# A change to a kernel

A Trainium2 kernel in Tile for eight cores. Each change is traced through the code before it is run; then its result is given, and at the end why.

## The inputs

From the reference program:

~~~python
kernel_name = 'mk_hybrid_d1_jaxref_r8_39ab5f'
~~~

The reference program's inputs, by name, type and shape, before any split over the cores:

~~~text
L0_attn_a_content: bfloat16 [4, 1024, 128]
L0_attn_a_Wq: bfloat16 [128, 128]
L0_attn_a_Wk: bfloat16 [128, 128]
L0_attn_a_Wv: bfloat16 [128, 128]
L0_attn_b_w_qkv: bfloat16 [384, 128]
L0_attn_b_w_out: bfloat16 [128, 128]
L0_attn_b_b_out: bfloat16 [128]
L0_ffn_router_w: bfloat16 [128, 8]
L0_ffn_expert_bias: bfloat16 [8]
L0_ffn_w1: bfloat16 [8, 128, 128]
L0_ffn_w2: bfloat16 [8, 128, 128]
L0_ffn_w3: bfloat16 [8, 128, 128]
L0_ffn_sw1: bfloat16 [128, 128]
L0_ffn_sw2: bfloat16 [128, 128]
L0_ffn_sw3: bfloat16 [128, 128]
~~~

## The kernel

This version passes the check below.

~~~python
import numpy as np
import concourse.bass as bass
import concourse.tile as tile
from concourse import mybir
F32 = mybir.dt.float32
BF16 = mybir.dt.bfloat16
I32 = mybir.dt.int32
U32 = mybir.dt.uint32
ALU = mybir.AluOpType
AF = mybir.ActivationFunctionType
AX = mybir.AxisListType
P = 128
H = 16
HD = 8
NE = 8
EPS = 1e-5
SCALE = HD ** -0.5
GROUPS = [list(range(8))]
def input_shard_spec():
    return {}
def _rope_table():
    inv = (1.0 / 10000.0 ** (np.arange(0, HD, 2, dtype=np.float32) / np.float32(HD))).astype(np.float32)
    t = np.arange(1024, dtype=np.float32)
    fr = t[:, None] * inv[None, :]
    c = np.cos(fr).T.astype(np.float32)
    s = np.sin(fr).T.astype(np.float32)
    cc = np.tile(np.concatenate([c, c], axis=0), (H, 1))
    ss = np.tile(np.concatenate([s, s], axis=0), (H, 1))
    return np.ascontiguousarray(np.stack([cc, ss], axis=1).reshape(P, 2, 2, 512).astype(np.float32))
def _size(shape):
    n = 1
    for d in shape[1:]:
        n *= d
    return n
class Ref:
    def __init__(self, tile, chain=(), shape=None):
        self.tile, self.chain, self.shape = tile, chain, shape
    def __getitem__(self, key):
        keys = key if isinstance(key, tuple) else (key,)
        shape = None
        if self.shape is not None:
            shape = []
            for d, k in zip(self.shape, keys + (slice(None),) * (len(self.shape) - len(keys))):
                if isinstance(k, slice):
                    shape.append(len(range(*k.indices(d))))
                elif not isinstance(k, int):
                    shape.append(1)
        return Ref(self.tile, self.chain + (("__getitem__", (key,), {}),), shape)
    def _then(self, name, shape, *a, **k):
        return Ref(self.tile, self.chain + ((name, a, k),), shape)
    def rearrange(self, *a, **k):
        return self._then("rearrange", None, *a, **k)
    def bitcast(self, *a):
        return self._then("bitcast", self.shape, *a)
    def broadcast_to(self, shape):
        return self._then("broadcast_to", list(shape), shape)
    def get(self):
        r = self.tile.real()
        for name, a, k in self.chain:
            r = getattr(r, name)(*a, **k)
        return r
class Lazy:
    def __init__(self, name, make, shape, dtype, slots=None, avail=0.0):
        self.name = name
        self.make, self.shape, self.dtype, self.slots, self.avail = make, list(shape), dtype, slots, avail
        self.obj, self.writers, self.readers, self.left, self.held = None, [], [], 0, False
    def real(self):
        if self.obj is None:
            self.obj = self.make()
        return self.obj
    def __getitem__(self, key):
        return Ref(self, (), self.shape)[key]
class Op:
    __slots__ = ("eng", "emit", "tiles", "cost", "prio", "deps", "end", "avail", "lag", "idx", "waits", "users", "what")
class Recorder:
    CROSS, SAME = 0.19, {"pe": 0.0, "act": 0.05, "dve": 0.13, "pool": 0.1, "sp": 0.1}
    def __init__(self):
        self.ops = []
        self.level = 1
        self.hold = 0.0
    def rec(self, eng, emit, reads, writes, cost, level=None, avail=0.0, lag=0.0):
        op = Op()
        op.what = " ".join(t.name for t in writes) + " <- " + " ".join(t.name for t in reads)
        op.eng, op.emit, op.cost, op.lag, op.idx = eng, emit, cost, lag, len(self.ops)
        op.prio = (self.level if level is None else level, op.idx)
        op.tiles = {id(t): t for t in (*reads, *writes)}.values()
        op.avail = max([avail, self.hold] + [t.avail for t in op.tiles])
        op.end, op.users = None, []
        deps = {}
        for t in reads:
            for w in t.writers:
                deps[w.idx] = w
        for t in writes:
            for o in t.readers:
                deps[o.idx] = o
            for w in t.writers:
                if w.eng != eng:
                    deps[w.idx] = w
        for t in op.tiles:
            t.left += 1
        for t in reads:
            t.readers.append(op)
        for t in writes:
            t.writers.append(op)
        deps.pop(op.idx, None)
        op.deps = list(deps.values())
        op.waits = len(op.deps)
        for d in op.deps:
            d.users.append(op)
        self.ops.append(op)
        return op
    def order(self):
        free = {e: 0.0 for e in self.SAME}
        cand = {e: [] for e in self.SAME}
        slots = {}
        for op in self.ops:
            if not op.waits:
                cand[op.eng].append(op)
            for t in op.tiles:
                if t.slots:
                    slots.setdefault(t.slots[0], [0.0] * t.slots[1])
        done = []
        def earliest(op):
            s = max(free[op.eng], op.avail)
            for d in op.deps:
                s = max(s, d.end + d.lag + (self.SAME[op.eng] if d.eng == op.eng else self.CROSS))
            need = {}
            for t in op.tiles:
                if t.slots and not t.held:
                    need[t.slots[0]] = need.get(t.slots[0], 0) + 1
            for tag, n in need.items():
                if len(slots[tag]) < n:
                    return None
                s = max(s, sorted(slots[tag])[n - 1])
            return s
        while len(done) < len(self.ops):
            best = None
            for e, ops in cand.items():
                starts = [(s, op) for op in ops for s in (earliest(op),) if s is not None]
                if not starts:
                    continue
                m = max(free[e], min(s for s, _ in starts)) + 0.02
                s, op = min(((s, op) for s, op in starts if s <= m), key=lambda x: x[1].prio)
                if best is None or s < best[0]:
                    best = (s, op)
            assert best is not None, "no instruction can go on"
            s, op = best
            cand[op.eng].remove(op)
            op.end = s + op.cost
            free[op.eng] = op.end
            for t in op.tiles:
                if t.slots and not t.held:
                    slots[t.slots[0]].remove(min(slots[t.slots[0]]))
                    t.held = True
                t.left -= 1
                if t.slots and not t.left:
                    slots[t.slots[0]].append(max(o.end for o in (*t.readers, *t.writers)) + self.CROSS)
            for u in op.users:
                u.waits -= 1
                if not u.waits:
                    cand[u.eng].append(u)
            done.append(op)
        self.length = max(o.end for o in done)
        return done
class Engine:
    def __init__(self, rec, name, real, cost):
        self.rec, self.name, self.real, self.cost = rec, name, real, cost
    def __getattr__(self, method):
        def call(level=None, sz=None, cost=None, also=(), **kw):
            writes = [v.tile for k, v in kw.items() if k in ("out", "accum_out") and isinstance(v, Ref)]
            reads = [v.tile for k, v in kw.items() if k not in ("out", "accum_out") and isinstance(v, Ref)]
            if cost is None:
                cost = self.cost(method, kw, sz)
            fn = getattr(self.real, method)
            def emit():
                fn(**{k: v.get() if isinstance(v, Ref) else v for k, v in kw.items()})
            return self.rec.rec(self.name, emit, [*reads, *also], writes, cost, level)
        return call
def _out_size(kw, sz):
    return sz if sz is not None else _size(kw["out"].shape)
def _pe_cost(method, kw, sz):
    ref = kw.get("rhs", kw.get("in_"))
    four = 4 if ref.tile.dtype == F32 else 1
    return 0.02 + four * 0.52e-3 * (sz or _out_size(kw, None))
def _act_cost(method, kw, sz):
    return 0.055 + 0.833e-3 * _out_size(kw, sz) + (0.1 if "accum_out" in kw else 0)
def _dve_cost(method, kw, sz):
    n = P if method == "bn_stats" else _out_size(kw, sz)
    if method == "tensor_reduce":
        n = sz or n
    ptr = any(isinstance(kw.get(k), Ref) for k in ("scalar1", "scalar"))
    fast = method == "tensor_tensor" and n >= 1024 and kw["out"].tile.dtype == BF16 and kw.get("op") == ALU.mult and sz is None
    return 0.07 + n * (0.53e-3 if fast else 1.05e-3) + (0.06 if ptr else 0)
def _pool_cost(method, kw, sz):
    return 0.15 + (1.0e-3 if method in ("affine_select", "memset") else 2.1e-3) * _out_size(kw, sz)
LIMIT = 64.0
def kernel(tc, ins, outs):
    nc = tc.nc
    out = outs[0]
    x_in = ins["L0_attn_a_content"].rearrange("b (h n) d -> b h n d", h=2)
    rtab = nc.inline_tensor(_rope_table())
    htab = nc.inline_tensor(np.repeat((np.arange(8) % 2).astype(np.float32), P).reshape(8, P, 1))
    pid = nc.sync.partition_id()
    batch, half = pid // 2, pid % 2
    vpid = nc.vector.partition_id()
    rec = Recorder()
    pe = Engine(rec, "pe", nc.tensor, _pe_cost)
    act = Engine(rec, "act", nc.scalar, _act_cost)
    vec = Engine(rec, "dve", nc.vector, _dve_cost)
    pool = Engine(rec, "pool", nc.gpsimd, _pool_cost)
    from contextlib import ExitStack
    with tc.sbuf_pool(name="cp", bufs=1) as cp, ExitStack() as st:
        def open_pools(st, s):
            return (st.enter_context(tc.sbuf_pool(name="wk" + s, bufs=3)), st.enter_context(tc.psum_pool(name="psS" + s, bufs=2)),
                    st.enter_context(tc.psum_pool(name="psY" + s, bufs=1)), st.enter_context(tc.psum_pool(name="psH" + s, bufs=3)))
        pools = list(open_pools(st, ""))
        def keep(name, shape, dt, avail=0.0):
            return Lazy(name, lambda: cp.tile(shape, dt, name=name), shape, dt, None, avail)
        def work(name, shape, dt, tag=None, bufs=3):
            tag = tag or name
            return Lazy(name, lambda: pools[0].tile(shape, dt, name=name, tag=tag, bufs=bufs), shape, dt, ("wk" + tag, bufs))
        def hps(shape, dt=F32):
            return Lazy("hps", lambda: pools[3].tile(shape, dt, name="hps", tag="hps"), shape, dt, ("hps", 3))
        def loaded(name, shape, dt, avail):
            t = keep(name, shape, dt, avail)
            return t, t.real()
        xn = []
        wa, wa_ = loaded("wa", [P, 3, P], BF16, 2.6)
        for j, n in ((1, "Wk"), (0, "Wq"), (2, "Wv")):
            nc.scalar.dma_start(out=wa_[:, j, :], in_=ins["L0_attn_a_" + n][:, :])
        for i, (hf, b) in enumerate(((half, 0), (half, 2), (1 - half, 0), (1 - half, 2))):
            t, t_ = loaded(f"xn{i}", [P, 2, P], BF16, 3.5 + 0.35 * i)
            nc.sync.dma_start(out=t_[:], in_=x_in[bass.ds(batch, 1), bass.ds(hf, 1), b * P:(b + 2) * P, :].rearrange("o q (b p) d -> p (o q b) d", p=P))
            xn.append(t)
        flag, flag_ = loaded("flag", [P, 1], F32, 5.5)
        nc.sync.dma_start(out=flag_[:], in_=htab[bass.ds(pid, 1), :, :].rearrange("o p f -> (o p) f"))
        wq_raw, wq_raw_ = loaded("wq_raw", [P, 4, P], BF16, 7.0)
        nc.sync.dma_start(out=wq_raw_[:, 0:3, :], in_=ins["L0_attn_b_w_qkv"].rearrange("(b e) d -> e b d", e=P))
        nc.sync.dma_start(out=wq_raw_[:, 3, :], in_=ins["L0_attn_b_w_out"][:, :])
        rw, rw_ = loaded("rw", [P, NE], BF16, 8.0)
        nc.sync.dma_start(out=rw_[:], in_=ins["L0_ffn_router_w"][:, :])
        ebias, ebias_ = loaded("ebias", [P, NE], F32, 16.0)
        bout, bout_ = loaded("bout", [P, P], F32, 16.0)
        w1, w1_ = loaded("w1", [P, 9, P], BF16, 14.0)
        w3, w3_ = loaded("w3", [P, 9, P], BF16, 14.0)
        w2, w2_ = loaded("w2", [P, 9, P], BF16, 14.0)
        for t_, r, sh in ((w1_, "L0_ffn_w1", "L0_ffn_sw1"), (w3_, "L0_ffn_w3", "L0_ffn_sw3"), (w2_, "L0_ffn_w2", "L0_ffn_sw2")):
            nc.sync.dma_start(out=t_[:, 8, :], in_=ins[sh][:, :])
            nc.sync.dma_start(out=t_[:, 0:8, :], in_=ins[r].rearrange("e d h -> d e h"))
        rope, rope_ = loaded("rope", [P, 2, 2, 512], F32, 18.0)
        nc.sync.dma_start(out=rope_[:, :, 0, :], in_=rtab[:, :, bass.ds(half, 1), :].rearrange("p a o t -> p a (o t)"))
        nc.sync.dma_start(out=rope_[:, :, 1, :], in_=rtab[:, :, bass.ds(1 - half, 1), :].rearrange("p a o t -> p a (o t)"))
        ones = keep("ones", [P, P], BF16)
        ident = keep("ident", [P, P], BF16)
        identf = keep("identf", [P, P], F32)
        hmask = [keep(f"hmask{i}", [P, 4, P], BF16) for i in range(4)]
        iota_e = keep("iota_e", [P, NE], F32)
        hone = keep("hone", [P, H, 1], BF16)
        rwf = keep("rwf", [P, NE], F32)
        rec.level = 0
        rec.rec("pool", lambda: nc.gpsimd.memset(ones.real()[:], 1.0), [], [ones], 0.3)
        pool.affine_select(out=ident[:], in_=ones[:], pattern=[[-1, P]], compare_op=ALU.is_equal, fill=0.0, base=0, channel_multiplier=1)
        pool.affine_select(out=hone[:], in_=ones[:, 0:H].rearrange("p (h o) -> p h o", o=1), pattern=[[-HD, H], [0, 1]], compare_op=ALU.is_ge, fill=0.0, base=0, channel_multiplier=1)
        for i in range(4):
            pool.affine_select(out=hmask[i][:], in_=hone[:, 4 * i:4 * i + 4, :].broadcast_to([P, 4, P]), pattern=[[HD, 4], [0, P]], compare_op=ALU.is_ge,
                               fill=0.0, base=HD - 1 + 4 * HD * i, channel_multiplier=-1)
        blk, blk2 = keep("blk", [P, P], BF16), keep("blk2", [P, P], BF16)
        def new_v(name, n):
            v = keep(name, [P, n, H, HD + 1], BF16)
            rec.rec("pool", lambda: nc.gpsimd.memset(v.real()[:, :, :, HD:HD + 1], 1.0), [], [v], 0.25)
            return v
        va = [new_v(f"va{c}", 2) for c in range(4)]
        rec.rec("pool", lambda: nc.gpsimd.iota(iota_e.real()[:], pattern=[[1, NE]], base=0, channel_multiplier=0, allow_small_or_imprecise_dtypes=True), [], [iota_e], 0.2)
        pool.tensor_copy(out=identf[:], in_=ident[:])
        pool.tensor_copy(out=rwf[:], in_=rw[:])
        rec.rec("pool", lambda: nc.gpsimd.dma_start(out=ebias_[:], in_=ins["L0_ffn_expert_bias"].rearrange("(o e) -> o e", o=1).broadcast_to([P, NE])), [], [], 0.8)
        rec.rec("pool", lambda: nc.gpsimd.dma_start(out=bout_[:], in_=ins["L0_attn_b_b_out"].rearrange("(o e) -> o e", o=1).broadcast_to([P, P])), [], [], 0.8)
        pool.tensor_scalar(out=w2[:], in0=w2[:], scalar1=0.5, scalar2=None, op0=ALU.mult)
        rec.level = 8
        pool.affine_select(out=blk[:].rearrange("p (h d) -> p h d", d=HD), in_=ones[:].rearrange("p (h d) -> p h d", d=HD), pattern=[[-HD, H], [0, HD]], compare_op=ALU.is_ge, fill=0.0, base=0, channel_multiplier=1, sz=P)
        pool.affine_select(out=blk2[:].rearrange("p (h d) -> p h d", d=HD), in_=blk[:].rearrange("p (h d) -> p h d", d=HD), pattern=[[HD, H], [0, HD]], compare_op=ALU.is_ge, fill=0.0, base=HD - 1, channel_multiplier=-1, sz=P)
        rec.level = 1
        def rsqrt(mv, n):
            v, y, t = (work(k, [P, n], F32) for k in ("rs_v", "rs_y", "rs_t"))
            vec.tensor_scalar(out=v[:], in0=mv[:, :, 1], scalar1=EPS, scalar2=256.0, op0=ALU.add, op1=ALU.mult)
            vec.tensor_scalar(out=y[:].bitcast(I32), in0=v[:].bitcast(I32), scalar1=1, scalar2=None, op0=ALU.logical_shift_right)
            vec.tensor_scalar(out=y[:].bitcast(I32), in0=y[:].bitcast(I32), scalar1=-1.0, scalar2=float(0x5F3759DF), op0=ALU.mult, op1=ALU.add)
            for c in (-3.0, -12.0):
                if n == 1:
                    vec.scalar_tensor_tensor(out=t[:], in0=y[:], scalar=y[:, 0:1], in1=v[:], op0=ALU.mult, op1=ALU.mult)
                else:
                    vec.tensor_tensor(out=t[:], in0=y[:], in1=y[:], op=ALU.mult)
                    vec.tensor_tensor(out=t[:], in0=t[:], in1=v[:], op=ALU.mult)
                vec.scalar_tensor_tensor(out=y[:], in0=t[:], scalar=c, in1=y[:], op0=ALU.add, op1=ALU.mult)
            return y
        def stats(blocks):
            n = len(blocks)
            mv = work("mv", [P, n, 2], F32)
            for b, x in enumerate(blocks):
                st6 = work("st6", [P, 6], F32, bufs=6)
                vec.bn_stats(out=st6[:], in_=x)
                vec.bn_aggr(out=mv[:, b, :], in_=st6[:])
            return mv, rsqrt(mv, n)
        def normalize(dst, x, mv, r, b):
            vec.tensor_scalar(out=dst, in0=x, scalar1=mv[:, b, 0:1], scalar2=r[:, b:b + 1], op0=ALU.subtract, op1=ALU.mult)
        def copy(eng, o, i, sz=None):
            if eng == "act":
                act.activation(out=o, in_=i, func=AF.Copy, sz=sz)
            else:
                vec.tensor_copy(out=o, in_=i, sz=sz)
        def normalized_T(dst, blocks, mv, r, b0, eng):
            n = len(blocks)
            pt = hps([P, n, P], BF16)
            for b, x in enumerate(blocks):
                xl = work("xl", [P, P], BF16, bufs=6)
                normalize(xl[:], x, mv, r, b0 + b)
                pe.transpose(out=pt[:, b, :], in_=xl[:], identity=ident[:])
            copy(eng, dst, pt[:].rearrange("p b t -> p (b t)"), n * P)
        big = {("q", a): [] for a in "ab"} | {("k", a): [] for a in "ab"}
        def note(which, t, n):
            m = keep(f"big_{which[0]}{which[1]}{len(big[which])}", [P, 1], F32)
            vec.tensor_reduce(out=m[:], in_=t[:], axis=AX.X, op=ALU.max, apply_absolute_value=True, sz=n, level=7)
            big[which].append(m)
        def bound(a):
            for w in "qk":
                acc, *rest = big[w, a]
                for m in rest:
                    vec.tensor_tensor(out=acc[:], in0=acc[:], in1=m[:], op=ALU.max, level=7)
            prod = keep(f"prod_{a}", [P, 1], BF16)
            vec.tensor_tensor(out=prod[:], in0=big["q", a][0][:], in1=big["k", a][0][:], op=ALU.mult, level=7)
            pb = hps([P, 1])
            pe.matmul(out=pb[:], lhsT=blk2[:], rhs=prod[:], start=True, stop=True, skip_group_check=True, level=7)
            return pb
        def q_masks(name, qsb, n):
            U = 8 // n
            res = []
            for h0 in range(0, H, U):
                qm = keep(f"{name}_{h0}", [P, U, n * P], BF16)
                for i in range(h0 // 4, (h0 + U) // 4):
                    for b in range(n):
                        vec.tensor_tensor(out=qm[:, 4 * i - h0:4 * i - h0 + 4, b * P:(b + 1) * P],
                                          in0=qsb[:, b * P:(b + 1) * P].rearrange("p (o t) -> p o t", o=1).broadcast_to([P, 4, P]),
                                          in1=hmask[i][:], op=ALU.mult, cost=0.335)
                res.append(qm)
            return res
        def mm(o, l, r, start=True, stop=True):
            pe.matmul(out=o, lhsT=l, rhs=r, start=start, stop=stop, skip_group_check=True)
        class YBank:
            def __init__(self, n):
                shape = [P, n, H, HD + 1]
                self.t = Lazy("y", lambda: pools[2].tile(shape, F32, name="y", tag="y"), shape, F32, ("y", 1))
                self.first = True
            def mm(self, b, h, d, l, r):
                nc.tensor.matmul(out=self.t.real()[:, b, h, d], lhsT=l, rhs=r, start=self.first, stop=False, skip_group_check=True)
                self.first = False
        every_d, ones_d, v_d = slice(0, HD + 1), slice(HD, HD + 1), slice(0, HD)
        def attention(yb, qm, n, keys, g0=None):
            nq = n * P
            U = 8 // n
            for kt, ks, vt, vi, kblk in keys:
                for j, h0 in enumerate(range(0, H, U)):
                    s = Lazy("s", lambda: pools[1].tile([P, U, nq], F32, name="s", tag="s"), [P, U, nq], F32, ("s", 2))
                    pt = work("pt", [P, U, nq], BF16, tag="pt", bufs=8)
                    def scores(s=s, kt=kt, ks=ks, q=qm[j]):
                        for u in range(U):
                            nc.tensor.matmul(out=s.real()[:, u, :], lhsT=kt.real()[:, ks], rhs=q.real()[:, u, :], start=True, stop=True, skip_group_check=True)
                    rec.rec("pe", scores, [kt, qm[j]], [s], 0.54, level=0)
                    act.activation(out=pt[:], in_=s[:], func=AF.Exp, scale=SCALE, level=5)
                    diag = g0 is not None and kblk is not None and g0 <= kblk < g0 + n
                    pd = None
                    if diag:
                        pd = work("pd", [P, U, P], BF16, bufs=4)
                        q0 = (kblk - g0) * P
                        pool.affine_select(out=pd[:], in_=pt[:, :, q0:q0 + P], pattern=[[0, U], [1, P]], compare_op=ALU.is_ge,
                                           fill=0.0, base=0, channel_multiplier=-1)
                    def values(pt=pt, pd=pd, vt=vt, vi=vi, kblk=kblk, h0=h0):
                        V, p_ = vt.real(), pt.real()
                        for u in range(U):
                            h = h0 + u
                            for qb in range(n):
                                l = p_[:, u, qb * P:(qb + 1) * P]
                                if g0 is None or kblk is None or kblk < g0 + qb:
                                    yb.mm(qb, h, every_d, l, V[:, vi, h, :])
                                else:
                                    yb.mm(qb, h, ones_d, l, V[:, vi, h, HD:HD + 1])
                                    if kblk == g0 + qb:
                                        yb.mm(qb, h, v_d, pd.real()[:, u, :], V[:, vi, h, 0:HD])
                    rec.rec("pe", values, [pt, vt] + ([pd] if diag else []), [yb.t], 0.21, level=6)
        def attn_norm(yb, n, dst):
            rc = work("rc", [P, n, H, 1], F32)
            vec.reciprocal(out=rc[:], in_=yb.t[:, :, :, HD:HD + 1], cost=0.07 + 0.1 * n)
            vec.tensor_tensor(out=dst.rearrange("p q (h d) -> p (q h) d", h=H),
                              in0=yb.t[:, :, :, 0:HD].rearrange("p q h d -> p (q h) d"),
                              in1=rc[:].rearrange("p q h o -> p (q h) o").broadcast_to([P, n * H, HD]), op=ALU.mult, sz=n * P)
        def ffn(x, xo, n):
            nq = n * P
            mv, r = stats([x[:, b, :] for b in range(n)])
            pt = hps([P, n, P])
            for b in range(n):
                xf = work("xf", [P, P], F32, bufs=4)
                normalize(xf[:], x[:, b, :], mv, r, b)
                pe.transpose(out=pt[:, b, :], in_=xf[:], identity=identf[:])
            xTf = work("xTf", [P, n, P], F32)
            xTh = work("xTh", [P, nq], BF16)
            vec.tensor_copy(out=xTf[:], in_=pt[:])
            vec.tensor_copy(out=xTh[:], in_=pt[:].rearrange("p b t -> p (b t)"))
            pl = hps([P, n, NE])
            for b in range(n):
                mm(pl[:, b, :], xTf[:, b, :], rwf[:])
            g = work("g", [P, n, NE], BF16)
            mx, sm = (work(k, [P, n], F32) for k in ("mx", "sm"))
            ex, exr, sel, t8, mk = (work(k, [P, n, NE], F32) for k in ("ex", "exr", "sel", "t8", "mk"))
            i8 = work("i8", [P, n, NE], U32)
            eq = work("eq", [P, n, 2, NE], F32)
            vec.tensor_reduce(out=mx[:], in_=pl[:], axis=AX.X, op=ALU.max, negate=True)
            for b in range(n):
                act.activation(out=ex[:, b, :], in_=pl[:, b, :], func=AF.Exp, bias=mx[:, b:b + 1], accum_out=sm[:, b:b + 1])
            vec.reciprocal(out=sm[:], in_=sm[:])
            for b in range(n):
                vec.scalar_tensor_tensor(out=sel[:, b, :], in0=ex[:, b, :], scalar=sm[:, b:b + 1], in1=ebias[:], op0=ALU.mult, op1=ALU.add)
                vec.max(out=t8[:, b, :], in_=sel[:, b, :])
                vec.max_index(out=i8[:, b, :], in_max=t8[:, b, :], in_values=sel[:, b, :])
                vec.tensor_scalar(out=exr[:, b, :], in0=ex[:, b, :], scalar1=sm[:, b:b + 1], scalar2=None, op0=ALU.mult)
                vec.tensor_tensor(out=eq[:, b, :, :], in0=i8[:, b, 0:2].rearrange("p (k o) -> p k o", o=1).broadcast_to([P, 2, NE]),
                                  in1=iota_e[:].rearrange("p (o e) -> p o e", o=1).broadcast_to([P, 2, NE]), op=ALU.is_equal)
            vec.tensor_tensor(out=mk[:], in0=eq[:, :, 0, :], in1=eq[:, :, 1, :], op=ALU.add)
            vec.tensor_tensor(out=g[:], in0=exr[:], in1=mk[:], op=ALU.mult)
            EG = 4 // n
            groups = [list(range(i, i + EG)) for i in range(0, 8, EG)] + [[8]]
            hid = []
            for es in groups:
                ne = len(es)
                if ne == 1:
                    ph = hps([P, 2, nq])
                    h1, h3 = ph[:, 0:1, :], ph[:, 1:2, :]
                else:
                    h1, h3 = hps([P, ne, nq])[:], hps([P, ne, nq])[:]
                for k, e in enumerate(es):
                    mm(h1[:, k, :], w1[:, e, :], xTh[:])
                th = work("th", [P, ne, nq], F32)
                act.activation(out=th[:], in_=h1, func=AF.Tanh, scale=0.5)
                for k, e in enumerate(es):
                    mm(h3[:, k, :], w3[:, e, :], xTh[:])
                a = work("a", [P, ne, nq], F32)
                vec.scalar_tensor_tensor(out=a[:], in0=th[:], scalar=1.0, in1=h1, op0=ALU.add, op1=ALU.mult)
                hh = work("hh", [P, ne, nq], BF16, bufs=10)
                vec.tensor_tensor(out=hh[:], in0=a[:], in1=h3, op=ALU.mult, sz=ne * nq)
                hid.append(hh)
            for es, hh in zip(groups[:-1], hid):
                gp = hps([P, EG, n, P])
                for k, e in enumerate(es):
                    for b in range(n):
                        pe.matmul(out=gp[:, k, b, :], lhsT=g[:, b, e:e + 1].broadcast_to([P, P]), rhs=ident[:], start=True, stop=True, skip_group_check=True, also=[hh])
                vec.tensor_tensor(out=hh[:], in0=hh[:], in1=gp[:].rearrange("p k b t -> p k (b t)"), op=ALU.mult, sz=EG * nq)
            py = hps([P, n, P])
            order = [(8, hid[-1], 0)] + [(e, hid[e // EG], e % EG) for e in range(8)]
            fresh = [True]
            for e, hh, k in order:
                for b in range(n):
                    def down(e=e, hh=hh, k=k, b=b):
                        nc.tensor.matmul(out=py.real()[:, b, :], lhsT=hh.real()[:, k, b * P:(b + 1) * P], rhs=w2.real()[:, e, :], start=fresh[0], stop=False, skip_group_check=True)
                        fresh[0] = False
                    rec.rec("pe", down, [hh, w2], [py], 0.08)
            vec.tensor_tensor(out=xo[:], in0=py[:], in1=x[:], op=ALU.add, sz=n * P)
        def fallback():
            with ExitStack() as fs:
                pools[:] = open_pools(fs, "f")
                fp = fs.enter_context(tc.sbuf_pool(name="fp", bufs=1))
                content = ins["L0_attn_a_content"]
                qtab = nc.inline_tensor(np.arange(1024, dtype=np.float32).reshape(8, P, 1))
                N = 1024
                def hold(name, shape, dt):
                    return Lazy(name, lambda: fp.tile(shape, dt, name=name), shape, dt)
                def flush():
                    ops, rec.ops = rec.ops, []
                    for op in ops:
                        op.emit()
                kpos = hold("kpos", [P, N], F32)
                qT, kT = (hold(k, [P, N], BF16) for k in ("qT", "kT"))
                V = hold("V", [P, 8, P], BF16)
                x2 = hold("fx2", [P, 8, P], F32)
                rec.ops = []
                for t in (qT, kT, V, x2):
                    rec.rec("pool", lambda t=t: nc.gpsimd.memset(t.real()[:], 0.0), [], [t], 0)
                rec.rec("pool", lambda: nc.gpsimd.iota(kpos.real()[:], pattern=[[1, N]], base=0, channel_multiplier=0, allow_small_or_imprecise_dtypes=True), [], [kpos], 0)
                flush()
                def tok(i):
                    return bass.ds(i * P, P)
                def project(x, i, rp):
                    mv, r = stats([x[:, 0, :]])
                    xT = work("fxT", [P, P], BF16)
                    normalized_T(xT[:], [x[:, 0, :]], mv, r, 0, "dve")
                    for j, dst in enumerate((qT, kT)):
                        pk = hps([P, 2, P])
                        if rp is None:
                            mm(pk[:, 0, :], wa[:, j, :], xT[:])
                            vec.tensor_copy(out=dst[:, tok(i)], in_=pk[:, 0, :], cost=0)
                        else:
                            mm(pk[:, 0, :], wT[:, j, :], xT[:])
                            mm(pk[:, 1, :], wrot[:, j, :], xT[:])
                            t1, t2 = work("ft1", [P, P], F32), work("ft2", [P, P], F32)
                            vec.tensor_tensor(out=t1[:], in0=pk[:, 0, :], in1=rp[:, 0, :], op=ALU.mult)
                            vec.tensor_tensor(out=t2[:], in0=pk[:, 1, :], in1=rp[:, 1, :], op=ALU.mult)
                            vec.tensor_tensor(out=dst[:, tok(i)], in0=t1[:], in1=t2[:], op=ALU.add, cost=0)
                    pv = hps([P, P])
                    mm(pv[:], xT[:], (wa if rp is None else wT)[:, 2, :])
                    vec.tensor_copy(out=V[:, bass.ds(i, 1), :], in_=pv[:], cost=0)
                def heads(i, at, causal):
                    qb = work("fqb", [P, P], BF16)
                    vec.tensor_copy(out=qb[:], in_=qT[:, tok(i)])
                    qp = work("fqp", [P, 1], F32)
                    if causal:
                        rec.rec("sp", lambda: nc.sync.dma_start(out=qp.real()[:], in_=qtab[bass.ds(i, 1), :, :].rearrange("o p f -> (o p) f")), [], [qp], 0)
                    for h in range(H):
                        qm = work("fqm", [P, P], BF16)
                        vec.tensor_tensor(out=qm[:], in0=qb[:], in1=hmask[h // 4][:, h % 4, :], op=ALU.mult)
                        s = Lazy("s", lambda: pools[1].tile([P, N], F32, name="s", tag="s"), [P, N], F32)
                        for k in range(2):
                            mm(s[:, k * 512:(k + 1) * 512], qm[:], kT[:, k * 512:(k + 1) * 512])
                        mx, sm, rc = (work("f" + k, [P, 1], F32) for k in ("mx", "sm", "rc"))
                        vec.tensor_reduce(out=mx[:], in_=s[:], axis=AX.X, op=ALU.max, negate=True)
                        vec.tensor_scalar(out=mx[:], in0=mx[:], scalar1=SCALE, scalar2=None, op0=ALU.mult)
                        p = work("fp", [P, N], BF16)
                        act.activation(out=p[:], in_=s[:], func=AF.Exp, scale=SCALE, bias=mx[:, 0:1], accum_out=sm[:])
                        vec.reciprocal(out=rc[:], in_=sm[:])
                        if causal:
                            pm = work("fpm", [P, N], BF16)
                            vec.scalar_tensor_tensor(out=pm[:], in0=kpos[:], scalar=qp[:, 0:1], in1=p[:], op0=ALU.is_le, op1=ALU.mult)
                            p = pm
                        pt, pts = hps([P, 8, P], BF16), work("fpt", [P, 8, P], BF16)
                        for k in range(8):
                            pe.transpose(out=pt[:, k, :], in_=p[:, k * P:(k + 1) * P], identity=ident[:])
                        vec.tensor_copy(out=pts[:], in_=pt[:])
                        y = hps([P, HD])
                        for k in range(8):
                            mm(y[:], pts[:, k, :], V[:, k, h * HD:(h + 1) * HD], start=k == 0, stop=k == 7)
                        vec.tensor_scalar(out=at[:, h * HD:(h + 1) * HD], in0=y[:], scalar1=rc[:, 0:1], scalar2=None, op0=ALU.mult)
                with tc.For_i(0, 4, 1) as b:
                    def load(i):
                        x = work("fx", [P, 1, P], BF16)
                        rec.rec("sp", lambda: nc.sync.dma_start(out=x.real()[:], in_=content[bass.ds(b, 1), tok(i), :].rearrange("o p d -> p o d")), [], [x], 0)
                        return x
                    with tc.For_i(0, 8, 1) as i:
                        project(load(i), i, None)
                        flush()
                    with tc.For_i(0, 8, 1) as i:
                        x = load(i)
                        at = work("fat", [P, P], F32)
                        heads(i, at, True)
                        x1, xo = work("fx1", [P, 1, P], F32), work("fxo", [P, 1, P], F32)
                        vec.tensor_tensor(out=x1[:, 0, :], in0=at[:], in1=x[:, 0, :], op=ALU.add)
                        ffn(x1, xo, 1)
                        vec.tensor_copy(out=x2[:, bass.ds(i, 1), :], in_=xo[:], cost=0)
                        flush()
                    with tc.For_i(0, 8, 1) as i:
                        rp, x = work("frp", [P, 2, P], F32), work("fx2b", [P, 1, P], F32)
                        rec.rec("sp", lambda: nc.sync.dma_start(out=rp.real()[:], in_=rtab.rearrange("p a o (k t) -> p a (o k) t", t=P)[:, :, bass.ds(i, 1), :].rearrange("p a k t -> p a (k t)")), [], [rp], 0)
                        vec.tensor_copy(out=x[:], in_=x2[:, bass.ds(i, 1), :])
                        project(x, i, rp)
                        flush()
                    with tc.For_i(0, 8, 1) as i:
                        at = work("fab", [P, P], BF16)
                        heads(i, at, False)
                        pt, oT = hps([P, P], BF16), work("foT", [P, P], BF16)
                        pe.transpose(out=pt[:], in_=at[:], identity=ident[:])
                        vec.tensor_copy(out=oT[:], in_=pt[:])
                        po, x, x3 = hps([P, P]), work("fx2c", [P, P], F32), work("fx3", [P, 1, P], F32)
                        mm(po[:], oT[:], wT[:, 3, :])
                        vec.tensor_tensor(out=x[:], in0=x2[:, bass.ds(i, 1), :], in1=bout[:], op=ALU.add)
                        vec.tensor_tensor(out=x3[:, 0, :], in0=po[:], in1=x[:], op=ALU.add)
                        xo = work("fxob", [P, 1, P], BF16)
                        ffn(x3, xo, 1)
                        rec.rec("sp", lambda: nc.sync.dma_start(out=out[bass.ds(b, 1), tok(i), :].rearrange("o p d -> p o d"), in_=xo.real()[:]), [xo], [], 0)
                        flush()
        CHK = [(0, 2), (2, 1), (3, 1)]
        ka = [keep(f"ka{c}", [P, 2 * P], BF16) for c in range(4)]
        own = [xn[b // 2][:, b % 2, :] for b in range(4)]
        def piece(c, mv, r, b0, eng):
            xaT = keep(f"xaT{c}", [P, 2 * P], BF16)
            normalized_T(xaT[:], [xn[c][:, b, :] for b in range(2)], mv, r, b0, eng)
            pk = hps([P, 2 * P])
            mm(pk[:], wa[:, 1, :], xaT[:])
            copy(eng, ka[c][:], pk[:])
            note(("k", "a"), ka[c], 2 * P)
            if c < 2:
                pq = hps([P, 2 * P])
                mm(pq[:], wa[:, 0, :], xaT[:])
                qsb = keep(f"qsb{c}", [P, 2 * P], BF16)
                vec.tensor_copy(out=qsb[:], in_=pq[:])
                note(("q", "a"), qsb, 2 * P)
                for k, (b0_, n) in enumerate(CHK):
                    if b0_ // 2 == c and k == 0:
                        qma[k] = q_masks(f"qma{k}", qsb[:, 0:n * P], n)
            pv = hps([P, 2, P])
            for b in range(2):
                mm(pv[:, b, :], xaT[:, b * P:(b + 1) * P], wa[:, 2, :])
            dst = va[c][:, :, :, 0:HD].rearrange("p b h d -> p (b h) d")
            src = pv[:].rearrange("p b (h d) -> p (b h) d", h=H)
            if c < 2:
                vec.tensor_copy(out=dst, in_=src, sz=2 * P)
            else:
                vec.tensor_scalar(out=dst, in0=src, scalar1=flag[:, 0:1], scalar2=None, op0=ALU.mult, sz=2 * P)
            return qsb if c < 2 else None
        qma = [None] * len(CHK)
        mv, r = stats([xn[0][:, b, :] for b in range(2)])
        qsbs = [piece(0, mv, r, 0, "act"), None]
        rec.hold = 6.6
        mv, r = stats([xn[c][:, b, :] for c in (1, 2, 3) for b in range(2)])
        qsbs[1] = piece(1, mv, r, 0, "dve")
        for c in (2, 3):
            piece(c, mv, r, 2 * c - 2, "dve")
        rec.hold = 14.0
        for k, (b0, n) in enumerate(CHK):
            if k:
                o = b0 % 2 * P
                qma[k] = q_masks(f"qma{k}", qsbs[b0 // 2][:, o:o + n * P], n)
        wT = keep("wT", [P, 4, P], BF16)
        wrot = keep("wrot", [P, 2, P], BF16)
        pw = hps([P, 4, P], BF16)
        for j in range(4):
            pe.transpose(out=pw[:, j, :], in_=wq_raw[:, j, :], identity=ident[:])
        vec.tensor_copy(out=wT[:], in_=pw[:])
        for j in range(2):
            src = wT[:, j, :].rearrange("p (h a i) -> p h a i", h=H, a=2)
            dst = wrot[:, j, :].rearrange("p (h a i) -> p h a i", h=H, a=2)
            vec.tensor_scalar(out=dst[:, :, 0, :], in0=src[:, :, 1, :], scalar1=-1.0, scalar2=None, op0=ALU.mult, sz=64)
            vec.tensor_copy(out=dst[:, :, 1, :], in_=src[:, :, 0, :], sz=64)
        rec.hold = 0.0
        rec.level = 0
        vb_t = [[new_v(f"vb{o}{c}", n) for c, (b0, n) in enumerate(CHK)] for o in range(2)]
        rec.level = 1
        kb_t = [[keep(f"kb{o}{c}", [P, n * P], BF16) for c, (b0, n) in enumerate(CHK)] for o in range(2)]
        x2 = [keep(f"x2_{c}", [P, n, P], F32) for c, (b0, n) in enumerate(CHK)]
        x2b = [keep(f"x2b_{c}", [P, n, P], F32) for c, (b0, n) in enumerate(CHK)]
        qmb = [None] * len(CHK)
        def gather(dst, src, pattern):
            def emit():
                d, s_ = dst.real(), src.real()
                with tc.collective(replica_groups=GROUPS, shared_outs=[d[:]], sems=1) as cc:
                    (recv,) = cc.sems
                    cc.remote_dma_broadcast_einops(d[:], s_[:], remote_sem=recv, repeat=pattern)
                    cc.wait_inc(recv, 16, acquire=[d[:]])
            rec.rec("pool", emit, [src], [dst], 3.6)
        def rotated(dst, xT, j, o, b0, n):
            nq = n * P
            pos = b0 * P
            pk = hps([P, 2, nq])
            mm(pk[:, 0, :], wT[:, j, :], xT[:])
            mm(pk[:, 1, :], wrot[:, j, :], xT[:])
            t1, t2 = work("t1", [P, nq], F32), work("t2", [P, nq], F32)
            vec.tensor_tensor(out=t1[:], in0=pk[:, 0, :], in1=rope[:, 0, o, pos:pos + nq], op=ALU.mult, sz=nq)
            vec.tensor_tensor(out=t2[:], in0=pk[:, 1, :], in1=rope[:, 1, o, pos:pos + nq], op=ALU.mult, sz=nq)
            vec.tensor_tensor(out=dst[:], in0=t1[:], in1=t2[:], op=ALU.add)
        def values_b(xT, o, c, n):
            pv = hps([P, n, P])
            for b in range(n):
                mm(pv[:, b, :], xT[:, b * P:(b + 1) * P], wT[:, 2, :])
            vec.tensor_copy(out=vb_t[o][c][:, :, :, 0:HD].rearrange("p b h d -> p (b h) d"), in_=pv[:].rearrange("p b (h d) -> p (b h) d", h=H), sz=n * P)
        for c, (b0, n) in enumerate(CHK):
            order = list(range(8))
            if c:
                order.remove(b0)
                order.insert(0, b0)
            yb = YBank(n)
            attention(yb, qma[c], n, [(ka[k // 2], slice((k % 2) * P, (k % 2 + 1) * P), va[k // 2], k % 2, k if k < 4 else None) for k in order], g0=b0)
            at = work("at", [P, n, P], F32)
            attn_norm(yb, n, at[:])
            x1 = work("x1", [P, n, P], F32)
            for b in range(n):
                vec.tensor_tensor(out=x1[:, b, :], in0=at[:, b, :], in1=own[b0 + b], op=ALU.add)
            ffn(x1, x2[c], n)
            mv, r = stats([x2[c][:, b, :] for b in range(n)])
            xbT = keep(f"xbT{c}", [P, n * P], BF16)
            normalized_T(xbT[:], [x2[c][:, b, :] for b in range(n)], mv, r, 0, "dve")
            every = keep(f"every{c}", [P, 8, n * P], BF16)
            gather(every, xbT, "R p f -> S p R f")
            rotated(kb_t[0][c], xbT, 1, 0, b0, n)
            qsb = work("qsb", [P, n * P], BF16)
            rotated(qsb, xbT, 0, 0, b0, n)
            note(("q", "b"), qsb, n * P)
            note(("k", "b"), kb_t[0][c], n * P)
            values_b(xbT, 0, c, n)
            qmb[c] = q_masks(f"qmb{c}", qsb, n)
            xoT = keep(f"xoT{c}", [P, n * P], BF16)
            vec.tensor_copy(out=xoT[:], in_=every[:].rearrange("p (a b) t -> p a b t", b=2)[:, bass.ds(vpid // 2, 1), bass.ds(1 - vpid % 2, 1), :].rearrange("p a b t -> p (a b t)"))
            rotated(kb_t[1][c], xoT, 1, 1, b0, n)
            note(("k", "b"), kb_t[1][c], n * P)
            values_b(xoT, 1, c, n)
            pool.tensor_tensor(out=x2b[c][:], in0=x2[c][:], in1=bout[:].rearrange("p (o d) -> p o d", o=1).broadcast_to([P, n, P]), op=ALU.add)
        xo_all = [keep(f"xo{c}", [P, n * P + (0 if c else 2)], BF16) for c, (b0, n) in enumerate(CHK)]
        for i, a in enumerate("ab"):
            pb = bound(a)
            vec.tensor_scalar(out=xo_all[0][:, CHK[0][1] * P + i:CHK[0][1] * P + i + 1], in0=pb[:], scalar1=SCALE, scalar2=LIMIT, op0=ALU.mult, op1=ALU.is_le, level=7)
        rows = out.rearrange("b n d -> (b n) d").rearrange("(r k p) d -> k p r d", r=8, p=P)
        for c, (b0, n) in enumerate(CHK):
            yb = YBank(n)
            attention(yb, qmb[c], n, [(kb_t[o][kc], slice(b * P, (b + 1) * P), vb_t[o][kc], b, None)
                                      for kc in range(len(CHK)) for o in range(2) for b in range(CHK[kc][1])])
            at = work("atb", [P, n, P], BF16)
            attn_norm(yb, n, at[:])
            pt = hps([P, n, P], BF16)
            for b in range(n):
                pe.transpose(out=pt[:, b, :], in_=at[:, b, :], identity=ident[:])
            oT = work("oT", [P, n, P], BF16)
            vec.tensor_copy(out=oT[:], in_=pt[:])
            po = hps([P, n, P])
            x3 = work("x3", [P, n, P], F32)
            for b in range(n):
                mm(po[:, b, :], oT[:, b, :], wT[:, 3, :])
            vec.tensor_tensor(out=x3[:], in0=po[:], in1=x2b[c][:], op=ALU.add)
            xo = xo_all[c]
            ffn(x3, xo[:, 0:n * P].rearrange("p (b f) -> p b f", b=n), n)
            every2 = keep(f"every2_{c}", [P, 8] + xo.shape[1:], BF16)
            gather(every2, xo, "R p f -> S p R f")
            for b in range(n):
                rec.rec("sp", lambda b=b, e=every2, b0=b0: nc.sync.dma_start(out=rows[b0 + b], in_=e.real()[:, :, b * P:(b + 1) * P]), [every2], [], 1.5)
            if not c:
                pc = hps([1, 8, 2])
                pe.matmul(out=pc[:], lhsT=ones[:, 0:1], rhs=every2[:, :, n * P:n * P + 2], start=True, stop=True, skip_group_check=True, level=7, sz=16)
                low, bad = keep("low", [1, 1], F32), keep("bad", [1, 1], I32)
                vec.tensor_reduce(out=low[:], in_=pc[:], axis=AX.XY, op=ALU.min, sz=16, level=7)
                vec.tensor_scalar(out=bad[:], in0=low[:], scalar1=P - 0.5, scalar2=None, op0=ALU.is_lt, level=7)
        order = rec.order()
        with tc.manual_schedule():
            for op in order:
                op.emit()
        st.close()
        unsafe = nc.values_load(bad.real()[:], min_val=0, max_val=1)
        with tc.If(unsafe > 0):
            fallback()
~~~

## The check

Each version is built for the chip and then run in the instruction-level simulator with its race detector on. The run must end, and the outputs must be finite and agree with the reference within bounds. A version can fail by a data race, a semaphore race, a deadlock, NaN or inf, wrong values, a read of memory that it has not written, or a refusal by the build. The simulator fills memory that was never written with NaN and refuses most reads of bytes that still belong to an earlier tile. Tile gives a tile its slot at its first write; tiles of one tag take their slots in the order in which the code first writes them, while other ready work may be reordered; a deadlock over slots is found when the kernel is built. The race detector takes semaphore waits and drains, with what follows from them, as order. Queue order serves between TensorE's matmuls and transposes, except in the row-tile case below; on another engine it does not order a compute instruction's write after an earlier compute instruction's read, whatever the distance. It also counts as data races, when nothing orders them, two engines on one PSUM bank and 32-partition quadrant, reads included; two matmuls from different row tiles of one tiling mode into one bank and quadrant; and two Pool instructions in which different Q7 cores both read or both write the same 16 partitions, the cores being counted from each operand's start partition. A wait on an engine's compute instruction covers its earlier compute instructions. Most reads of SBUF or PSUM bytes last written under another tensor's name are refused, padding included.

## Change 1, to the kernel above

~~~diff
--- before.py
+++ after.py
@@ -10,6 +10,8 @@
 AF = mybir.ActivationFunctionType
 AX = mybir.AxisListType
 P = 128
+SUM_S = 1e-10
+SUM_R = 1e20
 H = 16
 HD = 8
 NE = 8
@@ -264,7 +266,6 @@
         for i in range(4):
             pool.affine_select(out=hmask[i][:], in_=hone[:, 4 * i:4 * i + 4, :].broadcast_to([P, 4, P]), pattern=[[HD, 4], [0, P]], compare_op=ALU.is_ge,
                                fill=0.0, base=HD - 1 + 4 * HD * i, channel_multiplier=-1)
-        blk, blk2 = keep("blk", [P, P], BF16), keep("blk2", [P, P], BF16)
         def new_v(name, n):
             v = keep(name, [P, n, H, HD + 1], BF16)
             rec.rec("pool", lambda: nc.gpsimd.memset(v.real()[:, :, :, HD:HD + 1], 1.0), [], [v], 0.25)
@@ -276,9 +277,6 @@
         rec.rec("pool", lambda: nc.gpsimd.dma_start(out=ebias_[:], in_=ins["L0_ffn_expert_bias"].rearrange("(o e) -> o e", o=1).broadcast_to([P, NE])), [], [], 0.8)
         rec.rec("pool", lambda: nc.gpsimd.dma_start(out=bout_[:], in_=ins["L0_attn_b_b_out"].rearrange("(o e) -> o e", o=1).broadcast_to([P, P])), [], [], 0.8)
         pool.tensor_scalar(out=w2[:], in0=w2[:], scalar1=0.5, scalar2=None, op0=ALU.mult)
-        rec.level = 8
-        pool.affine_select(out=blk[:].rearrange("p (h d) -> p h d", d=HD), in_=ones[:].rearrange("p (h d) -> p h d", d=HD), pattern=[[-HD, H], [0, HD]], compare_op=ALU.is_ge, fill=0.0, base=0, channel_multiplier=1, sz=P)
-        pool.affine_select(out=blk2[:].rearrange("p (h d) -> p h d", d=HD), in_=blk[:].rearrange("p (h d) -> p h d", d=HD), pattern=[[HD, H], [0, HD]], compare_op=ALU.is_ge, fill=0.0, base=HD - 1, channel_multiplier=-1, sz=P)
         rec.level = 1
         def rsqrt(mv, n):
             v, y, t = (work(k, [P, n], F32) for k in ("rs_v", "rs_y", "rs_t"))
@@ -316,21 +314,6 @@
                 normalize(xl[:], x, mv, r, b0 + b)
                 pe.transpose(out=pt[:, b, :], in_=xl[:], identity=ident[:])
             copy(eng, dst, pt[:].rearrange("p b t -> p (b t)"), n * P)
-        big = {("q", a): [] for a in "ab"} | {("k", a): [] for a in "ab"}
-        def note(which, t, n):
-            m = keep(f"big_{which[0]}{which[1]}{len(big[which])}", [P, 1], F32)
-            vec.tensor_reduce(out=m[:], in_=t[:], axis=AX.X, op=ALU.max, apply_absolute_value=True, sz=n, level=7)
-            big[which].append(m)
-        def bound(a):
-            for w in "qk":
-                acc, *rest = big[w, a]
-                for m in rest:
-                    vec.tensor_tensor(out=acc[:], in0=acc[:], in1=m[:], op=ALU.max, level=7)
-            prod = keep(f"prod_{a}", [P, 1], BF16)
-            vec.tensor_tensor(out=prod[:], in0=big["q", a][0][:], in1=big["k", a][0][:], op=ALU.mult, level=7)
-            pb = hps([P, 1])
-            pe.matmul(out=pb[:], lhsT=blk2[:], rhs=prod[:], start=True, stop=True, skip_group_check=True, level=7)
-            return pb
         def q_masks(name, qsb, n):
             U = 8 // n
             res = []
@@ -354,6 +337,7 @@
                 nc.tensor.matmul(out=self.t.real()[:, b, h, d], lhsT=l, rhs=r, start=self.first, stop=False, skip_group_check=True)
                 self.first = False
         every_d, ones_d, v_d = slice(0, HD + 1), slice(HD, HD + 1), slice(0, HD)
+        oks = []
         def attention(yb, qm, n, keys, g0=None):
             nq = n * P
             U = 8 // n
@@ -386,9 +370,14 @@
                                     if kblk == g0 + qb:
                                         yb.mm(qb, h, v_d, pd.real()[:, u, :], V[:, vi, h, 0:HD])
                     rec.rec("pe", values, [pt, vt] + ([pd] if diag else []), [yb.t], 0.21, level=6)
-        def attn_norm(yb, n, dst):
+        def attn_norm(yb, n, dst, name):
             rc = work("rc", [P, n, H, 1], F32)
             vec.reciprocal(out=rc[:], in_=yb.t[:, :, :, HD:HD + 1], cost=0.07 + 0.1 * n)
+            both, most, ok = work("both", [P, n, H, 1], F32), work("most", [P, 1], F32), keep(f"ok_{name}", [P, 1], F32)
+            vec.scalar_tensor_tensor(out=both[:], in0=yb.t[:, :, :, HD:HD + 1], scalar=SUM_S, in1=rc[:], op0=ALU.mult, op1=ALU.add, level=7, sz=n * H)
+            vec.tensor_reduce(out=most[:], in_=both[:], axis=AX.XYZ, op=ALU.add, level=7, sz=n * H)
+            vec.tensor_scalar(out=ok[:], in0=most[:], scalar1=SUM_R, scalar2=None, op0=ALU.is_le, level=7)
+            oks.append(ok)
             vec.tensor_tensor(out=dst.rearrange("p q (h d) -> p (q h) d", h=H),
                               in0=yb.t[:, :, :, 0:HD].rearrange("p q h d -> p (q h) d"),
                               in1=rc[:].rearrange("p q h o -> p (q h) o").broadcast_to([P, n * H, HD]), op=ALU.mult, sz=n * P)
@@ -581,13 +570,11 @@
             pk = hps([P, 2 * P])
             mm(pk[:], wa[:, 1, :], xaT[:])
             copy(eng, ka[c][:], pk[:])
-            note(("k", "a"), ka[c], 2 * P)
             if c < 2:
                 pq = hps([P, 2 * P])
                 mm(pq[:], wa[:, 0, :], xaT[:])
                 qsb = keep(f"qsb{c}", [P, 2 * P], BF16)
                 vec.tensor_copy(out=qsb[:], in_=pq[:])
-                note(("q", "a"), qsb, 2 * P)
                 for k, (b0_, n) in enumerate(CHK):
                     if b0_ // 2 == c and k == 0:
                         qma[k] = q_masks(f"qma{k}", qsb[:, 0:n * P], n)
@@ -664,7 +651,7 @@
             yb = YBank(n)
             attention(yb, qma[c], n, [(ka[k // 2], slice((k % 2) * P, (k % 2 + 1) * P), va[k // 2], k % 2, k if k < 4 else None) for k in order], g0=b0)
             at = work("at", [P, n, P], F32)
-            attn_norm(yb, n, at[:])
+            attn_norm(yb, n, at[:], f"a{c}")
             x1 = work("x1", [P, n, P], F32)
             for b in range(n):
                 vec.tensor_tensor(out=x1[:, b, :], in0=at[:, b, :], in1=own[b0 + b], op=ALU.add)
@@ -677,27 +664,22 @@
             rotated(kb_t[0][c], xbT, 1, 0, b0, n)
             qsb = work("qsb", [P, n * P], BF16)
             rotated(qsb, xbT, 0, 0, b0, n)
-            note(("q", "b"), qsb, n * P)
-            note(("k", "b"), kb_t[0][c], n * P)
             values_b(xbT, 0, c, n)
             qmb[c] = q_masks(f"qmb{c}", qsb, n)
             xoT = keep(f"xoT{c}", [P, n * P], BF16)
             vec.tensor_copy(out=xoT[:], in_=every[:].rearrange("p (a b) t -> p a b t", b=2)[:, bass.ds(vpid // 2, 1), bass.ds(1 - vpid % 2, 1), :].rearrange("p a b t -> p (a b t)"))
             rotated(kb_t[1][c], xoT, 1, 1, b0, n)
-            note(("k", "b"), kb_t[1][c], n * P)
             values_b(xoT, 1, c, n)
             pool.tensor_tensor(out=x2b[c][:], in0=x2[c][:], in1=bout[:].rearrange("p (o d) -> p o d", o=1).broadcast_to([P, n, P]), op=ALU.add)
-        xo_all = [keep(f"xo{c}", [P, n * P + (0 if c else 2)], BF16) for c, (b0, n) in enumerate(CHK)]
-        for i, a in enumerate("ab"):
-            pb = bound(a)
-            vec.tensor_scalar(out=xo_all[0][:, CHK[0][1] * P + i:CHK[0][1] * P + i + 1], in0=pb[:], scalar1=SCALE, scalar2=LIMIT, op0=ALU.mult, op1=ALU.is_le, level=7)
+        low = keep("low", [1, len(CHK)], F32)
+        xo_all = [keep(f"xo{c}", [P, n * P + 1], BF16) for c, (b0, n) in enumerate(CHK)]
         rows = out.rearrange("b n d -> (b n) d").rearrange("(r k p) d -> k p r d", r=8, p=P)
         for c, (b0, n) in enumerate(CHK):
             yb = YBank(n)
             attention(yb, qmb[c], n, [(kb_t[o][kc], slice(b * P, (b + 1) * P), vb_t[o][kc], b, None)
                                       for kc in range(len(CHK)) for o in range(2) for b in range(CHK[kc][1])])
             at = work("atb", [P, n, P], BF16)
-            attn_norm(yb, n, at[:])
+            attn_norm(yb, n, at[:], f"b{c}")
             pt = hps([P, n, P], BF16)
             for b in range(n):
                 pe.transpose(out=pt[:, b, :], in_=at[:, b, :], identity=ident[:])
@@ -711,15 +693,19 @@
             xo = xo_all[c]
             ffn(x3, xo[:, 0:n * P].rearrange("p (b f) -> p b f", b=n), n)
             every2 = keep(f"every2_{c}", [P, 8] + xo.shape[1:], BF16)
+            for ok in oks[:-1]:
+                vec.tensor_tensor(out=oks[-1][:], in0=oks[-1][:], in1=ok[:], op=ALU.mult, level=7)
+            vec.tensor_copy(out=xo[:, n * P:n * P + 1], in_=oks[-1][:], level=7)
+            oks.clear()
             gather(every2, xo, "R p f -> S p R f")
             for b in range(n):
                 rec.rec("sp", lambda b=b, e=every2, b0=b0: nc.sync.dma_start(out=rows[b0 + b], in_=e.real()[:, :, b * P:(b + 1) * P]), [every2], [], 1.5)
-            if not c:
-                pc = hps([1, 8, 2])
-                pe.matmul(out=pc[:], lhsT=ones[:, 0:1], rhs=every2[:, :, n * P:n * P + 2], start=True, stop=True, skip_group_check=True, level=7, sz=16)
-                low, bad = keep("low", [1, 1], F32), keep("bad", [1, 1], I32)
-                vec.tensor_reduce(out=low[:], in_=pc[:], axis=AX.XY, op=ALU.min, sz=16, level=7)
-                vec.tensor_scalar(out=bad[:], in0=low[:], scalar1=P - 0.5, scalar2=None, op0=ALU.is_lt, level=7)
+            pc = hps([1, 8])
+            pe.matmul(out=pc[:], lhsT=ones[:, 0:1], rhs=every2[:, :, n * P], start=True, stop=True, skip_group_check=True, level=7, sz=8)
+            vec.tensor_reduce(out=low[:, c:c + 1], in_=pc[:], axis=AX.X, op=ALU.min, sz=8, level=7)
+        lowest, bad = keep("lowest", [1, 1], F32), keep("bad", [1, 1], I32)
+        vec.tensor_reduce(out=lowest[:], in_=low[:], axis=AX.X, op=ALU.min, sz=4, level=7)
+        vec.tensor_scalar(out=bad[:], in0=lowest[:], scalar1=P - 0.5, scalar2=None, op0=ALU.is_lt, level=7)
         order = rec.order()
         with tc.manual_schedule():
             for op in order:
~~~

### Trace

1. Hunks, in order.
   - SUM_S = 1e-10 and SUM_R = 1e20 are added.
   - `blk`, `blk2`, their two selects and the `rec.level = 8` around them go; so do `big`, `note` and `bound`.
   - `oks` is added. `attn_norm` gains a name and three Vector instructions over new work tags `both`, `most` and kept tiles `ok_*`.
   - The `note` calls and the `bound` loop go.
   - `low` becomes [1, 3], and every `xo` becomes n*P+1 columns.
   - Phase two multiplies the flags together, copies the result into the last column, and gathers. The `pc` matmul and reduction then run for all three chunks, with a final `lowest` and `bad`.

2. Removed names. Does anything still read `blk2`, `big`, `note`, `bound` or `prod`? `fallback` uses `hmask`, `ident`, `identf`, `wa`, `wT`, `wrot`, `bout`, `rtab`, `ffn` and `stats`; none of the removed ones. `LIMIT` is left unused. `rec.level = 1` still follows the Pool setup, so later levels are unchanged. The removed `note` ops held no pool slot except `pb` in `hps`, and nothing waited on them but the removed flag columns.

3. `both`: `in0=yb.t[:, :, :, HD:HD + 1], scalar=SUM_S, in1=rc[:]`. One input is PSUM and the other SBUF, which satisfies the Trainium skill's PSUM page: at most one Vector tensor input from PSUM. Output is fp32 SBUF [128, n, 16, 1], matching both inputs. All start at partition 0, so the two-quadrant hazard does not arise. `rc` is written by the `reciprocal` just before, and the recorder puts a dependency on it because `rc` is in `reads`. `yb.t` has all `values` ops as writers, so all are dependencies too.

4. `most`: `tensor_reduce(... axis=AX.XYZ, op=ALU.add)` over three free dims to [128, 1] fp32. The old code reduced [1, 8, 2] with XY to [1, 1], the same convention one dim larger. Output is fp32, so a low-precision accumulation check has nothing to catch. `ok` is [128, 1] from an immediate compare. No operand is broadcast, and each tile is wholly written before it is read.

5. Can the level-7 reader of `yb.t` starve the single `y` slot? The next YBank needs slot ("y", 1); it is returned when `t.left` reaches 0, after `reciprocal`, `both` and the final multiply. `both` needs only a `both` slot (3) and finished inputs, so it is a candidate on Vector as soon as `rc` ends. Other Vector work goes first, but that work is finite: the next chunk's values wait on `y`, while `ffn` of the present chunk does not. So `order()` always has a candidate and the assert is not met. Delay only.

6. Slot order in the new tags. Chunk 0's `both` must run before chunk 1's `y` exists, so `both` and `rc` tiles are first written in chunk order. Six tiles of `both` go through three slots; each is released by its own `most`, whose priority (7, idx) is lower in idx than the next chunk's. `most` tiles are released by `ok` likewise. Emission follows `order`, and a new tile is admitted only after some earlier one has emitted its last use. With one chain in chunk order on one engine, the released slot is the oldest in the ordinary course.

7. PSUM bank exposure. `both` is one more Vector read of bank `y`, and the following YBank's first matmul writes that bank. That is a new tile in the same slot, so its first write waits for all readers of the old tile. Within a chunk all matmuls precede by the dependency. No other engine reads `y`. No conflict is left.

8. Flag flow by hand. Phase one leaves oks = [a0, a1, a2]. Phase two c=0 appends b0; `for ok in oks[:-1]` multiplies a0, a1, a2 into b0. Each multiply reads and writes `ok_b0`, so the second depends on the first through `t.writers`. Then `tensor_copy(out=xo[:, n * P:n * P + 1], in_=oks[-1][:])` writes column 256, and `oks.clear()`. For c=1: [b1], an empty loop, column 128. For c=2: [b2], column 128. The names ok_a0..ok_b2 are distinct, so the bufs=1 pool gives each its own bytes.

9. Does the gather wait for the flag? `gather` records reads [src] with src = `xo`; the copy is recorded before it, so it is in `xo.writers`, as is the `ffn` sum over columns 0..n*P-1. All 257 (or 129) columns are written before the send, so no NaN travels.

10. Sizes. Row bytes of `xo`: 514 for c=0 (was 516), 258 for c=1 and 2 (was 256). `every2` is [128, 8, 257] and [128, 8, 129], built from `xo.shape[1:]`, so source and destination agree in `"R p f -> S p R f"`. Block R starts at R*514 bytes, a multiple of 2, which the Trainium skill's SBUF page accepts for bf16. Could a 514-byte row fail a word rule in the remote broadcast? The Trainium skill states no such rule; this remains a small open doubt. Space shrinks on balance: two 256-byte tiles and 17 small ones go, while the additions are small tiles and 16 bytes on each of two gathers.

11. `rows` stores read `e.real()[:, :, b * P:(b + 1) * P]`, columns below n*P, so the flag column never reaches the output.

12. The count. `rhs=every2[:, :, n * P]` is [128, 8] with step 257 or 129 elements, within 16 bits; lhsT is [128, 1] bf16, output `hps([1, 8])` fp32, 32 bytes in one bank. The matmul depends on the gather through `every2.writers`. A good run sums 128 ones exactly. `tensor_reduce` writes `low[:, c:c + 1]` for c = 0, 1, 2, all three columns, and `lowest` depends on all three writers. 128 < 127.5 is false, so `bad` = 0. `pc` holds one of three `hps` slots until its reduction, which needs no further `hps` slot, so no hold-and-wait.

13. Values. The compared sum is at most 32 terms of y*1e-10 + 1/y. Every key, masked ones included, adds exp(score) to y through `ones_d`, so y is near 1000 for moderate scores and the sum near 0.03, far below 1e20. On a chip, an infinite y gives infinity and a NaN fails `is_le`, so either sends the run to the fallback. Did the old limit of 64 guard something in ordinary inputs? Scores from normalized rows would have to near 88 for exp to overflow; the printed lines do not give the weights, but nothing suggests that. The normalization multiply itself is unchanged.

14. Cross-core order. The emission order is computed from the same recorder on every core with run-time ids only in operands, so the six collectives keep the same sequence everywhere. Each `every2` is its own kept buffer, so no incoming write meets an earlier use.

15. Weighing. No certain fault was found. The riskiest new access is the level-7 read of `yb.t` in `both` against the next bank's first matmul, closed by the single `y` slot being returned only when `t.left` is 0. The odd row length in the gather is the residual risk, as a build refusal. The forecast is that the version passes.

Verdict before the run: it passes the check (chance of passing: 82 in 100).

### Result

The version passed the check.

## Why change 1 passed

A near version read memory that it had not written, or went out of bounds:

~~~text
concourse.bass_interp.WorkerFailure: Worker process crashed during simulation: 1 (exit code 1)
Worker 1 raised RuntimeError: Attempt to read data for sbuf tensor xo0_3323 (id: 443) accessed memory that's partially uninitialized
~~~

From that version to this one:

~~~diff
--- before.py
+++ after.py
@@ -694,11 +694,11 @@
             ffn(x3, xo[:, 0:n * P].rearrange("p (b f) -> p b f", b=n), n)
             every2 = keep(f"every2_{c}", [P, 8] + xo.shape[1:], BF16)
-            gather(every2, xo, "R p f -> S p R f")
-            for b in range(n):
-                rec.rec("sp", lambda b=b, e=every2, b0=b0: nc.sync.dma_start(out=rows[b0 + b], in_=e.real()[:, :, b * P:(b + 1) * P]), [every2], [], 1.5)
             for ok in oks[:-1]:
                 vec.tensor_tensor(out=oks[-1][:], in0=oks[-1][:], in1=ok[:], op=ALU.mult, level=7)
             vec.tensor_copy(out=xo[:, n * P:n * P + 1], in_=oks[-1][:], level=7)
             oks.clear()
+            gather(every2, xo, "R p f -> S p R f")
+            for b in range(n):
+                rec.rec("sp", lambda b=b, e=every2, b0=b0: nc.sync.dma_start(out=rows[b0 + b], in_=e.real()[:, :, b * P:(b + 1) * P]), [every2], [], 1.5)
             pc = hps([1, 8])
             pe.matmul(out=pc[:], lhsT=ones[:, 0:1], rhs=every2[:, :, n * P], start=True, stop=True, skip_group_check=True, level=7, sz=8)
~~~

The easiest place to break was the flag column of `xo`. `ffn` writes only `xo[:, 0:n * P]`; column `n * P` (256 for chunk 0, in a row of 257) is written by `vec.tensor_copy(out=xo[:, n * P:n * P + 1], in_=oks[-1][:], level=7)` alone. `gather` sends the whole row, `s_[:]`.

The deciding rule is in the code. `Recorder.rec` builds an instruction's dependencies from writers already recorded: `for t in reads: for w in t.writers`. Here the copy is recorded before `gather(every2, xo, ...)`, so the send depends on both the sum and the copy, whatever their levels.

In the near version the gather was recorded first. It then depended on the sum only, and the later copy took the gather as a reader to wait for (`for o in t.readers`). The send therefore always preceded the flag write. Its message names `xo0_3323` as "partially uninitialized"; the missing part is column 256, the only column the sum does not write. The lines that differ only move the gather and its stores below the copy.

`bad` is 0 only where every partition's sum of `both` is at most `SUM_R`, for every chunk and core; the result does not show whether the fallback ran.

On a chip. No chip run of this version is shown, and a pass in the simulator leaves that open.

The trace in hindsight. The forecast was right. Step 9 decided it: "the copy is recorded before it, so it is in `xo.writers`".

Step 2 is false in "held no pool slot except `pb` in `hps`": `note(("q", "b"), qsb, n * P)` also held a slot of work tag `qsb`.

Step 13 is false in "Every key, masked ones included, adds exp(score) to y through `ones_d`": keys with `kblk < g0 + qb` or `kblk` None go through `every_d`, whose last column is the sum. The total is unaffected.

Step 10 left the 514-byte row open; the build and run settle that for the simulator. Step 13 guessed at the size of the scores; the pass settles correct output for these inputs only. Step 15 ranked the `y` bank read as riskiest, although step 9's order was the delicate one.

To carry over. When a column is added to a buffer that a recorded send reads whole, check that its writer is recorded before the send: this recorder makes a read depend only on earlier-recorded writers.
